# A change to a kernel

A Trainium2 kernel in raw Bass for eight cores. Each change is traced through the code before it is run; then its result is given, and at the end why.

## The inputs

From the reference program:

~~~python
kernel_name = 'mk_sandwich_d1_jaxref_1024_971cbe'
def setup_inputs(seed: int = 0):
    np.random.seed(seed)
    _w = jnp.asarray
    def _L0_attn_setup():
        import jax, jax.numpy as jnp
        import numpy as np
        B, N, D_IN, D_OUT = (4, 2048, 1024, 1024)
        key = jax.random.key(seed)
        k = jax.random.split(key, 6)
        x = jax.random.normal(k[0], (B, N, D_IN), dtype=jnp.float32)
        sc_in = 1.0 / np.sqrt(D_IN)
        sc_out = 1.0 / np.sqrt(D_OUT)
        W_spin = jax.random.uniform(k[1], (D_OUT, D_IN), jnp.float32, -sc_in, sc_in)
        b_spin = jax.random.uniform(k[2], (D_OUT,), jnp.float32, -sc_in, sc_in)
        W_global = jax.random.uniform(k[3], (D_OUT, D_OUT), jnp.float32, -sc_out, sc_out)
        W_J = jax.random.uniform(k[4], (D_OUT, D_OUT), jnp.float32, -sc_out, sc_out)
        beta = jnp.ones((1,), dtype=jnp.float32)
        return {'x': x, 'W_spin': W_spin, 'b_spin': b_spin, 'W_global': W_global, 'W_J': W_J, 'beta': beta}
    _L0_attn_in = _L0_attn_setup()
    def _L0_ffn_setup():
        import jax, jax.numpy as jnp
        import numpy as np
        DIM = 1024
        HIDDEN = 3072
        SCALE = 1.0 / 127.0
        def _dequant(w_int, dtype):
            return w_int.astype(dtype) * jnp.asarray(SCALE, dtype)
        key = jax.random.key(seed)
        k_x, k_g, k_u, k_d = jax.random.split(key, 4)
        x = jax.random.normal(k_x, (4, 2048, DIM), dtype=jnp.float32)
        w_gate = jax.random.randint(k_g, (HIDDEN, DIM), -127, 128, dtype=jnp.int32)
        w_up = jax.random.randint(k_u, (HIDDEN, DIM), -127, 128, dtype=jnp.int32)
        w_down = jax.random.randint(k_d, (DIM, HIDDEN), -127, 128, dtype=jnp.int32)
        return {'x': x, 'w_gate': w_gate, 'w_up': w_up, 'w_down': w_down}
    _L0_ffn_in = _L0_ffn_setup()
    _d = {
        "L0_attn_x": _L0_attn_in["x"],
        "L0_attn_W_spin": _L0_attn_in["W_spin"],
        "L0_attn_b_spin": _L0_attn_in["b_spin"],
        "L0_attn_W_global": _L0_attn_in["W_global"],
        "L0_attn_W_J": _L0_attn_in["W_J"],
        "L0_attn_beta": _L0_attn_in["beta"],
        "L0_ffn_w_gate": _L0_ffn_in["w_gate"],
        "L0_ffn_w_up": _L0_ffn_in["w_up"],
        "L0_ffn_w_down": _L0_ffn_in["w_down"],
    }
    _x0 = _d["L0_attn_x"]
    _d["L0_attn_x"] = jax.random.normal(jax.random.fold_in(jax.random.key(seed), 1), (4, 4096, 1024), dtype=_x0.dtype)
    del _x0
    return _d
~~~

## The kernel

This version passes the check below. Parts that the changes do not touch are left out, as marked.

~~~python
import numpy as np
from contextlib import ExitStack
import concourse.bass as bass
import concourse.mybir as mybir
from concourse.bass_utils import run_bass_kernel_spmd
F32 = mybir.dt.float32
BF16 = mybir.dt.bfloat16
I32 = mybir.dt.int32
AF = mybir.ActivationFunctionType
ALU = mybir.AluOpType
AX = mybir.AxisListType
P = 128
N = 4096
T = 2048
D = 1024
H = 3072
KC = D // P
HC = H // P
NT = N // P
NQ = T // P
NBLK = N // 512
EPS = 1e-5
INV32 = 1.0 / 32.0
EPS4 = EPS * 127.0 * 127.0
RSQRT_MAGIC = float(0x5F3759DF)
KB = 1024
XSLOTS = 8
XAHEAD = 6
PHASE_A = ([("s", 0, 0), ("s", 1, 0), ("s", 0, 1), ("s", 1, 1)]
# ... lines 30 to 32 left out
DONE = {(kind, b): 4 * pos + 4 for pos, (kind, b, h) in enumerate(PHASE_A)
        if h == 1}
N_GRP = 4 * len(PHASE_A)
NPT = 8
SCALED_BY = "dadaadad"
UNITS = [(0, 0), (1, 0), (0, 1), (1, 1), (0, 2), (1, 2), (0, 3), (1, 3)]
N_UNIT = len(UNITS)
NPAIR = HC // 2
STEPS = [(p_, q_) for p_ in range(1, NPAIR) for q_ in range(2)]
N_STEP = len(STEPS)
PRODUCTS = [(0, 4, 0), (0, 4, 1), (0, 1, 0), (0, 1, 1)]
# ... lines 44 to 50 left out
POSITION = {prod: n for n, prod in enumerate(PRODUCTS)}
def product_done(it, m, gu):
    return POSITION[(it, m, gu)] + 1
def build_program():
    nc = bass.Bass("TRN2", target_bir_lowering=False)
    x_d = nc.dram_tensor("x", [N, D], F32, kind="ExternalInput").ap()
    wspT_d = nc.dram_tensor("wspT", [D, D], F32, kind="ExternalInput").ap()
    wjT_d = nc.dram_tensor("wjT", [D, D], F32, kind="ExternalInput").ap()
    wglT_d = nc.dram_tensor("wglT", [D, D], F32, kind="ExternalInput").ap()
    bcol_d = nc.dram_tensor("b_col", [P, KC], F32, kind="ExternalInput").ap()
    beta_d = nc.dram_tensor("beta_col", [P, 1], F32, kind="ExternalInput").ap()
    wg_d = nc.dram_tensor("wg", [HC, P, KC, P], I32, kind="ExternalInput").ap()
    wu_d = nc.dram_tensor("wu", [HC, P, KC, P], I32, kind="ExternalInput").ap()
    wdT_d = nc.dram_tensor("wdT", [H, D], I32, kind="ExternalInput").ap()
    out_d = nc.dram_tensor("out", [T, D], F32, kind="ExternalOutput").ap()
    x1_d = nc.dram_tensor("x1_sc", [T, D], F32, kind="ExternalOutput").ap()
    x_t = x_d.rearrange("(k p) d -> k p d", p=P)
    x1_t = x1_d.rearrange("(k p) d -> k p d", p=P)
    out_t = out_d.rearrange("(k p) d -> k p d", p=P)
# ... lines 70 to 74 left out
    with ctx:
        def sem(name):
            return ctx.enter_context(nc.semaphore(name))
        def sems(name, n):
            return [sem(f"{name}{i}") for i in range(n)]
        d_x = sems("d_x", XSLOTS)
# ... lines 81 to 90 left out
        d_x1st = sems("d_x1st", 2)
        d_gu = [sems("d_gu0_", 2), sems("d_gu1_", 2)]
        d_wd = sems("d_wd", HC // 2)
        d_x1ld = sems("d_x1ld", 4)
        d_out = sems("d_out", 4)
        v_seq = sem("v_seq")
        l_id = sem("l_id")
        v_var0 = sem("v_var0")
# ... lines 99 to 112 left out
        v_hs = sem("v_hs")
        v_var4 = sem("v_var4")
        v_c4 = sem("v_c4")
        v_o = sem("v_o")
        a_h2 = sem("a_h2")
        a_warm = sem("a_warm")
        a_sd0 = sem("a_sd0")
        a_xn = sem("a_xn")
# ... lines 121 to 126 left out
        a_sl = sem("a_sl")
        a_sd4 = sem("a_sd4")
        a_out = sem("a_out")
        p_tr = sem("p_tr")
        p_grp = sem("p_grp")
        p_g = sem("p_g")
        p_qk = sem("p_qk")
        p_pv = sem("p_pv")
        p_gate = sem("p_gate")
        p_up = sem("p_up")
        p_m = sem("p_m")
        p_dn = sem("p_dn")
        l_sg = sem("l_sg")
        l_h = sem("l_h")
        l_e = sem("l_e")
        base = (nc.sbuf_base + 31) // 32 * 32
        def at(name, shape, dt, off):
            return nc.alloc_sbuf_tensor_at(name, shape, dt, offset=base + off)
        eT = [at("eT_0", [P, KC, 1024], BF16, 0),
# ... lines 146 to 174 left out
               for i in range(6)]
        silu_b, t_4, t_13 = tmp[0:2], tmp[2:4], tmp[4:6]
        h_act = at("h_act", [P, HC, T], BF16, 96 * KB)
        x1b = at("x1b", [P, 4, D], F32, 16 * KB)
        ob = [at(f"ob{i}", [P, D], F32, o * KB)
              for i, o in enumerate((47, 51, 70, 74))]
        wd_home = ([192 + 4 * i for i in range(3)]
                   + [56 + 4 * i for i in range(3)]
                   + [4 * i for i in range(4)] + [32, 36])
        wdT = [at(f"wdT{c}", [P, 2, D], BF16, wd_home[c] * KB)
               for c in range(HC // 2)]
        so = [204 * KB]
        def small(name, n):
            t = at(name, [P, n], F32, so[0])
            so[0] += (4 * n + 31) // 32 * 32
            return t
# ... lines 191 to 194 left out
        st6 = small("st6", 48)
# ... lines 196 to 215 left out
        ps = ctx.enter_context(nc.psum_tensor("ps", [P, 8, 512], F32))
        def bank(i):
            return ps[:, i, :]
        def bank2(i):
            return ps[:, i:i + 2, :].rearrange("p a f -> p (a f)")
        def tbank(i):
            return ps[:, i, :].bitcast(BF16)
        def tokens(tiles, t):
            return tiles[t // 8], slice((t % 8) * P, (t % 8 + 1) * P)
        def w_operand(s_, gu, m):
            raw, ext = wraw[s_], wsum[s_]
            return {1: ext[:, gu, 0, :], 2: ext[:, gu, 1, :],
                    3: raw[:, gu, 0, 0:512], 4: raw[:, gu, 1, 512:1024],
                    5: ext[:, gu, 2, :], 6: raw[:, gu, 1, 0:512],
                    7: raw[:, gu, 0, 512:1024]}[m]
        def x_operand(q, m):
            xt, u = xn2T[q], u_x[q]
            return {1: u[:, 0], 2: xt[:, 0:4, 0:512], 3: xt[:, 0:4, 512:1024],
                    4: xt[:, 4:8, 0:512], 5: xt[:, 4:8, 512:1024],
                    6: u[:, 1], 7: u[:, 2]}[m]
        def h_place(it, h, tb):
            p_, q = STEPS[it]
            c0 = (2 * q + tb) * 512
            return h_act[:, 2 * p_ + h, c0:c0 + 512]
        def step_bank(it, gu, w):
            return 4 * (it % 2) + 2 * gu + w
        def p_view(q):
            return S_sb[:, q, :].bitcast(BF16)[:, 0:1024]
        def scaled(k):
            e = SCALED_BY[k]
            return ({"d": v_xn, "a": a_xn}[e], SCALED_BY[:k + 1].count(e))
        ND0 = SCALED_BY.count("d")
        def pv_bank(t):
            return 6 if t < NQ - 1 else 2
        block = ctx.enter_context(nc.Block())
        def sync_prog(sp):
            def xn_transpose(k):
                b = k // 4
                sp.wait_ge(v_xn, ND0 + k - NPT + 1)
                if b >= 3:
                    sp.wait_ge(p_grp, DONE[("s", b - 3)])
                sp.dma_start_transpose(
                    out=xnT[b % 3][:, :, (k % 4) * P:(k % 4 + 1) * P],
                    in_=xn[:, k % XSLOTS, :]).then_inc(d_xnT[k % XSLOTS], 16)
            def x_load(k):
                old = k - XSLOTS
                if old >= NPT:
                    sp.wait_ge(v_xn, ND0 + old - NPT + 1)
                else:
                    sp.wait_ge(*scaled(old))
                sp.dma_start(out=xs[:, k % XSLOTS, :], in_=x_t[k]
                             ).then_inc(d_x[k % XSLOTS], 16)
# ... lines 268 to 307 left out
                            out=xt[:, :, cols], in_=xn2[:]
                            ).then_inc(d_xn2T, 16)
            def x1_load(t):
                if t < 4:
                    sp.wait_ge(p_m, len(PRODUCTS))
                    sp.wait_ge(d_x1st[t % 2], 16 * (NQ // 2))
                else:
                    sp.wait_ge(v_o, t - 3)
                sp.dma_start(out=x1b[:, t % 4, :], in_=x1_t[t]
                             ).then_inc(d_x1ld[t % 4], 16)
            for t in range(4):
                x1_load(t)
            for t in range(NQ):
                if t + 4 < NQ:
                    x1_load(t + 4)
                if t < NQ - 1:
                    sp.wait_ge(a_out, t + 1)
                    sp.dma_start(out=out_t[t], in_=ob[t % 4][:]
                                 ).then_inc(d_out[t % 4], 16)
            sp.wait_ge(v_o, NQ + 1)
            sp.dma_start(out=out_t[NQ - 1][:, 512:D], in_=ob[3][:, 512:D]
                         ).then_inc(d_out[3], 16)
            for i in range(4):
                sp.wait_ge(d_out[i], 16 * (NQ // 4) + (16 if i == 3 else 0))
            for i in range(2):
                sp.wait_ge(d_x1st[i], 16 * (NQ // 2))
        def pool_prog(gp):
# ... lines 335 to 360 left out
            def load_pair(p_):
                s_ = p_ % 2
                for i in range(2):
                    for gu, w_d in enumerate((wg_d, wu_d)):
                        gp.dma_start(
                            out=wraw[s_][:, gu, i, :].rearrange(
                                "p (k f) -> p k f", f=P),
                            in_=w_d[2 * p_ + i]).then_inc(d_gu[s_][i], 16)
            def load_wd(c):
                gp.dma_start(out=wdT[c][:], in_=wd_r[:, 2 * c:2 * c + 2, :]
                             ).then_inc(d_wd[c], 16)
            gp.wait_ge(v_g, 1)
            for t in range(1, NQ + 2):
# ... lines 374 to 395 left out
            for it, (p_, q) in enumerate(STEPS):
                nxt = p_ + 1
                if q == 0 and nxt < NPAIR:
                    if p_ == 1:
                        gp.wait_ge(p_up, N_UNIT)
                    else:
                        gp.wait_ge(p_m, product_done(it - 1, 6, 1))
                    load_pair(nxt)
                if (p_, q) == (3, 1):
# ... lines 405 to 409 left out
                if (p_, q) == (NPAIR - 1, 0):
                    gp.wait_ge(p_m, product_done(it - 1, 6, 1))
                    for c in range(3, 6):
                        load_wd(c)
                if (p_, q) == (NPAIR - 1, 1):
                    gp.wait_ge(p_m, product_done(it - 1, 6, 1))
                    for c in range(6, 8):
                        load_wd(c)
# ... lines 418 to 424 left out
                gp.tensor_tensor(out=h_place(it, 0, 1), in0=t_4[0][:],
                                 in1=t_4[1][:], op=ALU.mult
                                 ).then_inc(l_h, 1)
                gp.wait_ge(a_sl, 4 * it + 2)
                gp.wait_ge(v_c, 4 * it + 4)
                gp.tensor_tensor(out=h_place(it, 1, 0), in0=t_13[0][:],
                                 in1=t_13[1][:], op=ALU.mult
                                 ).then_inc(l_h, 1)
            for c in range(8, HC // 2):
                load_wd(c)
        def pe_prog(pe):
            def tile_transposes(k):
                pe.wait_ge(*scaled(k))
                for j in range(KC):
                    tr = pe.transpose(tbank(k)[:, j * P:(j + 1) * P],
                                      xn[:, k, j * P:(j + 1) * P], ident[:])
                tr.then_inc(p_tr, 1)
# ... lines 442 to 444 left out
            for pos, (kind, b, h) in enumerate(PHASE_A):
                w = wspT if kind == "s" else wjT
                b0 = 4 * (pos % 2)
                def moving(i):
                    if kind == "s":
                        return xnT[b % 3][:, i, :]
                    return s_FM[:, i, b * 512:(b + 1) * 512]
# ... lines 452 to 458 left out
                if (kind, b, h) in (("s", 0, 0), ("s", 0, 1), ("e", 0, 0)):
                    if pos >= 2:
                        pe.wait_ge(a_ev, 4 * (pos - 1))
                    for i in range(KC):
# ... lines 463 to 468 left out
                        for c in range(4):
# ... lines 470 to 473 left out
                            if i == KC - 1:
                                mm.then_inc(p_grp, 1)
                        if pos == 0 and i < 4:
                            tile_transposes(4 + i)
                    continue
                for c in range(4):
# ... lines 480 to 482 left out
                    for i in range(KC):
                        mm = pe.matmul(bank(b0 + c), w[:, i, o:o + P],
                                       moving(i), start=(i == 0),
                                       stop=(i == KC - 1))
                    mm.then_inc(p_grp, 1)
            def scores(t):
                e_t, cols = tokens(eT, t)
# ... lines 490 to 535 left out
            for n, (hb, tb) in enumerate(UNITS):
# ... lines 537 to 553 left out
                for j in range(KC):
                    mm = pe.matmul(bank(4 + n % 4),
                                   wraw[0][:, 1, hb, j * P:(j + 1) * P],
                                   xt[:, j, :],
                                   start=(j == 0), stop=(j == KC - 1))
                mm.then_inc(p_up, 1)
            for it, m, gu in PRODUCTS:
                p_, q = STEPS[it]
                s_ = p_ % 2
                if m == 4:
                    if it >= 2 and gu == 0:
                        pe.wait_ge(a_sl, 4 * (it - 2) + 3)
                    elif it >= 2:
                        pe.wait_ge(v_hs, 2 * (it - 2) + 1)
                    elif it == 1:
                        pe.wait_ge(v_h, N_UNIT)
# ... lines 570 to 593 left out
                for j in range(4):
# ... lines 595 to 598 left out
                    else:
                        mm = pe.matmul(dst, w[:, j * P:(j + 1) * P],
                                       xo[:, j, :], start=False,
                                       stop=(j == 3), skip_group_check=True)
                mm.then_inc(p_m, 1)
            def down(t, chunks):
                for nb in range(2):
                    for c in chunks:
                        if t == 0 and nb == 0 and c % 2 == 0:
                            pe.wait_ge(d_wd[c // 2], 16)
                        mm = pe.matmul(bank(2 * (t % 4) + nb),
                                       h_act[:, c, t * P:(t + 1) * P],
                                       wdT[c // 2][:, c % 2,
                                                   nb * 512:(nb + 1) * 512],
                                       start=(c == 0), stop=(c == HC - 1))
                    if c == HC - 1:
                        mm.then_inc(p_dn, 1)
            pe.wait_ge(v_h, N_UNIT)
            pe.wait_ge(a_sl, 4 * (N_STEP - 1))
            pe.wait_ge(v_hs, 2 * (N_STEP - 1))
            pe.wait_ge(l_h, 2 * (N_STEP - 1))
            for t in range(4):
                if t == 2:
                    pe.wait_ge(a_sl, 4 * N_STEP)
                    pe.wait_ge(v_hs, 2 * N_STEP)
                    pe.wait_ge(l_h, 2 * N_STEP)
                down(t, range(HC // 2))
            for t in range(4):
                down(t, range(HC // 2, HC))
            for t in range(4, NQ):
                pe.wait_ge(v_o, t - 3)
                down(t, range(HC))
        def act_prog(s):
            for k in range(XSLOTS):
                s.dma_start(out=xs[:, k, :], in_=x_t[k]).then_inc(d_x[k], 16)
# ... lines 634 to 637 left out
            def xnT_copy(k):
                s.wait_ge(p_tr, k + 1)
                s.copy(out=xnT[k // 4][:, :, (k % 4) * P:(k % 4 + 1) * P],
                       in_=tbank(k).rearrange("p (j f) -> p j f", f=P)
                       ).then_inc(a_xnT, 1)
            def sqrt0(k):
                s.wait_ge(v_var0, k + 1)
                s.activation(out=sd0[:, k:k + 1],
                             in_=mv0[:, 2 * k + 1:2 * k + 2],
                             func=AF.Sqrt, bias=eps_col[:]).then_inc(a_sd0, 1)
# ... lines 648 to 701 left out
            def m4_copy(it, gu):
                s.wait_ge(p_m, product_done(it, 4, gu))
                if it >= 1:
                    s.wait_ge(l_h, 2 * (it - 1) + 1)
                s.copy(out=t_4[gu][:], in_=bank(step_bank(it, gu, 0))
                       ).then_inc(a_cp, 1)
            def bank_silu(it, w):
                s.wait_ge(p_m, product_done(it, (7, 6)[w], 0))
                if it >= 1:
                    s.wait_ge(v_hs, 2 * (it - 1) + 1 + w)
                else:
                    s.wait_ge(v_h, N_UNIT)
                s.activation(out=silu_b[w][:], in_=bank(step_bank(it, 0, w)),
                             func=AF.Silu).then_inc(a_sl, 1)
            m4_copy(0, 0)
            m4_copy(0, 1)
            for it in range(N_STEP):
                for gu in range(2):
                    s.wait_ge(p_m, product_done(it, 3, gu))
                    if it >= 1:
                        s.wait_ge(l_h, 2 * (it - 1) + 2)
                    s.copy(out=t_13[gu][:], in_=bank(step_bank(it, gu, 1))
                           ).then_inc(a_cp, 1)
# ... lines 725 to 729 left out
                    if it + 1 < N_STEP:
                        m4_copy(it + 1, w)
                    bank_silu(it, w)
            for t in range(NQ):
                par = t % 2
                s.wait_ge(v_var4, t + 1)
                if t >= 2:
                    s.wait_ge(v_o, t - 1)
                s.activation(out=sd4[:, par:par + 1],
                             in_=mv4[:, 2 * par + 1:2 * par + 2],
                             func=AF.Sqrt, bias=eps4_col[:]).then_inc(a_sd4, 1)
                f1 = D if t < NQ - 1 else 512
                s.wait_ge(v_c4, t + 1)
                if t == NQ - 1:
                    s.wait_ge(d_out[3], 16 * (NQ // 4 - 1))
                    s.activation(out=ob[3][:, 512:D], in_=bank(7),
                                 func=AF.Identity, bias=c4[:, par:par + 1],
                                 scale=r4[:, par:par + 1]).then_inc(a_h2, 1)
                s.wait_ge(v_o, t + 1)
                s.activation(out=ob[t % 4][:, 0:f1], in_=ob[t % 4][:, 0:f1],
                             func=AF.Identity, bias=c4[:, par:par + 1],
                             scale=1.0).then_inc(a_out, 1)
            s.wait_ge(a_out, NQ)
            s.dma_start(out=out_t[NQ - 1][:, 0:512], in_=ob[3][:, 0:512]
                        ).then_inc(d_out[3], 16)
        def vec_prog(v):
            seq = [0]
            def mark(i):
                i.then_inc(v_seq, 1)
                seq[0] += 1
            def settle():
                v.wait_ge(v_seq, seq[0])
            def rsqrt(y, var, m, sq):
# ... lines 763 to 788 left out
            def stats0(k):
                o = 12 * (k % 4)
                v.wait_ge(d_x[k], 16)
                v.bn_stats(out=st6[:, o:o + 6], in_=xs[:, k, 0:512])
                mark(v.bn_stats(out=st6[:, o + 6:o + 12],
                                in_=xs[:, k, 512:1024]))
                settle()
                v.bn_aggr(out=mv0[:, 2 * k:2 * k + 2],
                          in_=st6[:, o:o + 12]).then_inc(v_var0, 1)
            def scale0(k):
                v.wait_ge(a_sd0, k + 1)
# ... lines 800 to 855 left out
            def scores_out(t, q):
                n = 4 * t + q
                v.wait_ge(p_qk, n + 1)
                if t >= 1:
                    v.wait_ge(d_pT[q], 16 * t)
                v.tensor_scalar(out=S_sb[:, q, :], in0=bank2(2 * (n % 3)),
                                scalar1=INV32, scalar2=None, op0=ALU.mult,
                                op1=ALU.max,
                                accum_out=mx[:, 4 * (t % 2) + q:
                                             4 * (t % 2) + q + 1]
                                ).then_inc(v_sev, 1)
            def row_max(t):
                v.wait_ge(v_sev, 4 * t + 4)
                v.tensor_reduce(out=nmx[:, t % 2:t % 2 + 1],
                                in_=mx[:, 4 * (t % 2):4 * (t % 2) + 4],
                                op=ALU.max, axis=AX.X, negate=True
                                ).then_inc(v_nmax, 1)
            def row_sum(t):
                c = slice(t % 2, t % 2 + 1)
                v.wait_ge(a_exp, 4 * t + 4)
                mark(v.tensor_reduce(out=rtot[:, c],
                                     in_=rs[:, 4 * (t % 2):4 * (t % 2) + 4],
                                     op=ALU.add, axis=AX.X))
                settle()
                mark(v.reciprocal(out=rinv[:, c], in_=rtot[:, c]))
            def field(u):
                settle()
                v.wait_ge(p_pv, 4 * u + 4)
                v.wait_ge(l_sg, u + 1)
                v.scalar_tensor_tensor(out=sg[:], in0=bank2(pv_bank(u)),
                                       scalar=rinv[:, u % 2:u % 2 + 1],
                                       in1=sg[:], op0=ALU.mult, op1=ALU.add
                                       ).then_inc(v_z, 1)
            def stats(src, o):
                v.bn_stats(out=st6[:, o:o + 6], in_=src[:, 0:512])
                mark(v.bn_stats(out=st6[:, o + 6:o + 12],
                                in_=src[:, 512:1024]))
                settle()
                mark(v.bn_aggr(out=mv[:, o // 6:o // 6 + 2],
                               in_=st6[:, o:o + 12]))
                settle()
            def ln1_stats(u):
                v.wait_ge(a_tanh, u + 1)
                stats(a_bf, 0)
            def ln1_apply(u):
                rsqrt(nw[:, 8:9], mv[:, 1:2], 1.0, 1)
                v.wait_ge(d_xr[u % 2], 16 * (u // 2 + 1))
                v.scalar_tensor_tensor(out=xr[:, u % 2, :], in0=a_bf[:],
                                       scalar=nw[:, 8:9],
                                       in1=xr[:, u % 2, :],
                                       op0=ALU.mult, op1=ALU.add
                                       ).then_inc(v_x1, 1)
                mark(v.scalar_tensor_tensor(out=c1[:, u:u + 1],
                                            in0=mv[:, 0:1], scalar=-1.0,
                                            in1=nw[:, 8:9], op0=ALU.mult,
                                            op1=ALU.mult))
            def ln2_stats(u):
                v.wait_ge(v_x1, u + 1)
                stats(xr[:, u % 2, :], 12)
            def ln2_apply(u):
                rsqrt(nw[:, 9:10], mv[:, 3:4], 127.0 * 127.0, 1)
                if u >= 1:
                    v.wait_ge(d_xn2T, 16 * u)
                v.tensor_scalar(out=xn2[:], in0=xr[:, u % 2, :],
                                scalar1=mv[:, 2:3], scalar2=nw[:, 9:10],
                                op0=ALU.subtract, op1=ALU.mult
                                ).then_inc(v_xn2, 1)
# ... lines 923 to 936 left out
            def h_mul(n):
                hb, tb = UNITS[n]
                v.wait_ge(a_silu, n + 1)
                v.wait_ge(p_up, n + 1)
                v.tensor_tensor(
                    out=h_act[:, hb, tb * 512:(tb + 1) * 512],
                    in0=silu_b[n % 2][:], in1=bank(4 + n % 4), op=ALU.mult
                    ).then_inc(v_h, 1)
# ... lines 945 to 982 left out
            def weight_sum(p_, i):
                s_ = p_ % 2
                raw, ext = wraw[s_], wsum[s_]
                a11, a12 = raw[:, :, 0, 0:512], raw[:, :, 0, 512:1024]
                a21, a22 = raw[:, :, 1, 0:512], raw[:, :, 1, 512:1024]
                for h in range(2):
                    v.wait_ge(d_gu[s_][h], 32 * (p_ // 2 + 1))
                if i in (1, 2):
                    in0, in1 = ((a11, a12), (a21, a22))[i - 1]
                    op = v.scalar_tensor_tensor(
                        out=ext[:, :, 3 - i, :], in0=in0, scalar=-1.0,
                        in1=in1, op0=ALU.mult, op1=ALU.subtract)
                else:
                    out, in0, in1, alu = {
                        0: (ext[:, :, 0, :], a11, a22, ALU.add),
                        3: (a12, a12, a22, ALU.subtract),
                        4: (a21, a21, a11, ALU.subtract)}[i]
                    op = v.tensor_tensor(out=out, in0=in0, in1=in1, op=alu)
                op.then_inc(v_ws, 1)
# ... lines 1002 to 1016 left out
            def first_product(it, gu):
                v.wait_ge(p_m, product_done(it, 1, gu))
                v.wait_ge(a_cp, 4 * it + 1 + gu)
                if it == 0:
                    v.wait_ge(a_silu, N_UNIT)
                elif it >= 2 and gu == 0:
                    v.wait_ge(a_sl, 4 * (it - 2) + 4)
                v.tensor_tensor(out=bank(step_bank(it, gu, 1)),
                                in0=bank(step_bank(it, gu, 0)),
                                in1=t_4[gu][:], op=ALU.subtract
                                ).then_inc(v_w, 1)
# ... lines 1028 to 1031 left out
            for it, (p_, q) in enumerate(STEPS):
                for n, (m, out) in enumerate(((5, t_4), (2, t_13))):
                    for gu in range(2):
                        v.wait_ge(l_e, 2 * it + 1 + gu)
                        v.wait_ge(p_m, product_done(it, m, gu))
                        if n == 1:
                            v.wait_ge(v_c, 4 * it + 1 + gu)
                        v.tensor_tensor(out=out[gu][:], in0=t_13[gu][:],
                                        in1=bank(step_bank(it, gu, n)),
                                        op=ALU.subtract).then_inc(v_c, 1)
                more = p_ + 1 < NPAIR
                if more and q == 1:
                    weight_sum(p_ + 1, 2)
                    weight_sum(p_ + 1, 3)
                v.wait_ge(a_sl, 4 * it + 3)
                v.wait_ge(p_m, product_done(it, 7, 1))
                v.tensor_tensor(out=h_place(it, 0, 0), in0=silu_b[0][:],
                                in1=bank(step_bank(it, 1, 0)), op=ALU.mult
                                ).then_inc(v_hs, 1)
                if it + 1 < N_STEP:
                    first_product(it + 1, 0)
                    first_product(it + 1, 1)
                v.wait_ge(a_sl, 4 * it + 4)
                v.wait_ge(p_m, product_done(it, 6, 1))
                v.tensor_tensor(out=h_place(it, 1, 1), in0=silu_b[1][:],
                                in1=bank(step_bank(it, 1, 1)), op=ALU.mult
                                ).then_inc(v_hs, 1)
                if more and q == 0:
                    weight_sum(p_ + 1, 0)
                    weight_sum(p_ + 1, 1)
                elif more:
                    weight_sum(p_ + 1, 4)
            for t in range(NQ):
                par = t % 2
                slot = t % 4
                o = 24 * par
                v.wait_ge(p_dn, 2 * t + 1)
                v.bn_stats(out=st6[:, o:o + 6], in_=bank(2 * slot))
                v.wait_ge(p_dn, 2 * t + 2)
                mark(v.bn_stats(out=st6[:, o + 6:o + 12],
                                in_=bank(2 * slot + 1)))
                settle()
                v.bn_aggr(out=mv4[:, 2 * par:2 * par + 2],
                          in_=st6[:, o:o + 12]).then_inc(v_var4, 1)
                v.wait_ge(v_var4, t + 1)
                mark(v.tensor_scalar(out=nm4[:, par:par + 1],
# ... lines 1078 to 1086 left out
                v.scalar_tensor_tensor(out=c4[:, par:par + 1],
                                       in0=r4[:, par:par + 1],
                                       scalar=nm4[:, par:par + 1],
                                       in1=c1[:, t:t + 1], op0=ALU.mult,
                                       op1=ALU.add).then_inc(v_c4, 1)
                v.wait_ge(d_x1ld[slot], 16 * (t // 4 + 1))
                if t >= 4:
                    v.wait_ge(d_out[slot], 16 * (t // 4))
                f1 = D if t < NQ - 1 else 512
                v.scalar_tensor_tensor(out=ob[slot][:, 0:f1],
                                       in0=bank2(2 * slot)[:, 0:f1],
                                       scalar=r4[:, par:par + 1],
                                       in1=x1b[:, slot, 0:f1],
                                       op0=ALU.mult, op1=ALU.add
                                       ).then_inc(v_o, 1)
            v.wait_ge(a_h2, 1)
            v.tensor_tensor(out=ob[3][:, 512:D], in0=ob[3][:, 512:D],
                            in1=x1b[:, 3, 512:D], op=ALU.add
                            ).then_inc(v_o, 1)
        block.sync(sync_prog)
        block.gpsimd(pool_prog)
# ... lines 1108 to 1111 left out
_NC_CACHE = None
def _get_nc():
    global _NC_CACHE
    if _NC_CACHE is None:
        _NC_CACHE = build_program()
    return _NC_CACHE
# ... lines 1118 to 1136 left out
    wdT = np.ascontiguousarray(wd.T)
# ... lines 1138 to 1158 left out
~~~

## The check

Each version is built for the chip and then run in the instruction-level simulator with its race detector on. The run must end, and the outputs must be finite and agree with the reference within bounds. A version can fail by a data race, a semaphore race, a deadlock, NaN or inf, wrong values, a read of memory that it has not written, or a refusal by the build. The simulator fills memory that was never written with NaN and refuses most reads of bytes that still belong to an earlier tile. The race detector takes semaphore waits and drains, with what follows from them, as order. Queue order serves between TensorE's matmuls and transposes, except in the row-tile case below; on another engine it does not order a compute instruction's write after an earlier compute instruction's read, whatever the distance. It also counts as data races, when nothing orders them, two engines on one PSUM bank and 32-partition quadrant, reads included; two matmuls from different row tiles of one tiling mode into one bank and quadrant; and two Pool instructions in which different Q7 cores both read or both write the same 16 partitions, the cores being counted from each operand's start partition. A wait on an engine's compute instruction covers its earlier compute instructions. Most reads of SBUF or PSUM bytes last written under another tensor's name are refused, padding included.

## Change 1, to the kernel above

~~~diff
--- before.py
+++ after.py
@@ -51,6 +51,12 @@
 POSITION = {prod: n for n, prod in enumerate(PRODUCTS)}
 def product_done(it, m, gu):
     return POSITION[(it, m, gu)] + 1
+NPLAIN = 4
+N_DPAIR = (NQ - NPLAIN) // 2
+HALF = HC // 2
+DORDER = [3, 4, 1, 5, 2, 7, 6]
+def dproduct_done(r, m):
+    return 7 * r + DORDER.index(m) + 1
 def build_program():
     nc = bass.Bass("TRN2", target_bir_lowering=False)
     x_d = nc.dram_tensor("x", [N, D], F32, kind="ExternalInput").ap()
@@ -91,8 +97,8 @@
         d_x1st = sems("d_x1st", 2)
         d_gu = [sems("d_gu0_", 2), sems("d_gu1_", 2)]
         d_wd = sems("d_wd", HC // 2)
-        d_x1ld = sems("d_x1ld", 4)
-        d_out = sems("d_out", 4)
+        d_x1ld = sems("d_x1ld", 2)
+        d_out = sems("d_out", 3)
         v_seq = sem("v_seq")
         l_id = sem("l_id")
         v_var0 = sem("v_var0")
@@ -114,6 +120,9 @@
         v_var4 = sem("v_var4")
         v_c4 = sem("v_c4")
         v_o = sem("v_o")
+        v_b = sem("v_b")
+        v_as = sem("v_as")
+        v_f = sem("v_f")
         a_h2 = sem("a_h2")
         a_warm = sem("a_warm")
         a_sd0 = sem("a_sd0")
@@ -127,6 +136,7 @@
         a_sl = sem("a_sl")
         a_sd4 = sem("a_sd4")
         a_out = sem("a_out")
+        a_dc = sem("a_dc")
         p_tr = sem("p_tr")
         p_grp = sem("p_grp")
         p_g = sem("p_g")
@@ -135,10 +145,14 @@
         p_gate = sem("p_gate")
         p_up = sem("p_up")
         p_m = sem("p_m")
+        p_k0 = sem("p_k0")
         p_dn = sem("p_dn")
+        p_d = sem("p_d")
         l_sg = sem("l_sg")
         l_h = sem("l_h")
         l_e = sem("l_e")
+        l_as = sem("l_as")
+        l_de = sem("l_de")
         base = (nc.sbuf_base + 31) // 32 * 32
         def at(name, shape, dt, off):
             return nc.alloc_sbuf_tensor_at(name, shape, dt, offset=base + off)
@@ -175,9 +189,14 @@
                for i in range(6)]
         silu_b, t_4, t_13 = tmp[0:2], tmp[2:4], tmp[4:6]
         h_act = at("h_act", [P, HC, T], BF16, 96 * KB)
-        x1b = at("x1b", [P, 4, D], F32, 16 * KB)
+        x1b = at("x1b", [P, 2, D], F32, 16 * KB)
         ob = [at(f"ob{i}", [P, D], F32, o * KB)
-              for i, o in enumerate((47, 51, 70, 74))]
+              for i, o in enumerate((24, 28, 80))]
+        wds = {6: at("wds6", [P, HALF, 512], BF16, 40 * KB),
+               1: at("wds1", [P, HALF, 512], BF16, 68 * KB),
+               7: at("wds7", [P, HALF, 512], BF16, 84 * KB)}
+        c_3 = at("c_3", [P, 512], F32, 52 * KB)
+        c_4 = at("c_4", [P, 512], F32, 54 * KB)
         wd_home = ([192 + 4 * i for i in range(3)]
                    + [56 + 4 * i for i in range(3)]
                    + [4 * i for i in range(4)] + [32, 36])
@@ -239,6 +258,22 @@
             return h_act[:, 2 * p_ + h, c0:c0 + 512]
         def step_bank(it, gu, w):
             return 4 * (it % 2) + 2 * gu + w
+        def h_half(half, t):
+            return h_act[:, HALF * half:HALF * (half + 1),
+                         t * P:(t + 1) * P]
+        def h_operand(r, m):
+            a, b = NPLAIN + 2 * r, NPLAIN + 2 * r + 1
+            return {1: h_half(0, 2 * r), 2: h_half(1, 2 * r),
+                    5: h_half(0, 2 * r + 1), 3: h_half(0, a),
+                    4: h_half(1, b), 6: h_half(0, b), 7: h_half(1, a)}[m]
+        def wd_operand(m, c):
+            lo, hi = wdT[c // 2][:, c % 2], wdT[HALF // 2 + c // 2][:, c % 2]
+            if m in wds:
+                return wds[m][:, c, :]
+            return {2: lo[:, 0:512], 3: lo[:, 512:D], 4: hi[:, 0:512],
+                    5: hi[:, 512:D]}[m]
+        def dbank(r, name):
+            return bank(4 * (r % 2) + "ZXYW".index(name))
         def p_view(q):
             return S_sb[:, q, :].bitcast(BF16)[:, 0:1024]
         def scaled(k):
@@ -308,27 +343,27 @@
                             out=xt[:, :, cols], in_=xn2[:]
                             ).then_inc(d_xn2T, 16)
             def x1_load(t):
-                if t < 4:
+                if t < 2:
                     sp.wait_ge(p_m, len(PRODUCTS))
                     sp.wait_ge(d_x1st[t % 2], 16 * (NQ // 2))
                 else:
-                    sp.wait_ge(v_o, t - 3)
-                sp.dma_start(out=x1b[:, t % 4, :], in_=x1_t[t]
-                             ).then_inc(d_x1ld[t % 4], 16)
-            for t in range(4):
+                    sp.wait_ge(v_o, t - 1)
+                sp.dma_start(out=x1b[:, t % 2, :], in_=x1_t[t]
+                             ).then_inc(d_x1ld[t % 2], 16)
+            for t in range(2):
                 x1_load(t)
             for t in range(NQ):
-                if t + 4 < NQ:
-                    x1_load(t + 4)
+                if t + 2 < NQ:
+                    x1_load(t + 2)
                 if t < NQ - 1:
                     sp.wait_ge(a_out, t + 1)
-                    sp.dma_start(out=out_t[t], in_=ob[t % 4][:]
-                                 ).then_inc(d_out[t % 4], 16)
+                    sp.dma_start(out=out_t[t], in_=ob[t % 3][:]
+                                 ).then_inc(d_out[t % 3], 16)
             sp.wait_ge(v_o, NQ + 1)
-            sp.dma_start(out=out_t[NQ - 1][:, 512:D], in_=ob[3][:, 512:D]
-                         ).then_inc(d_out[3], 16)
-            for i in range(4):
-                sp.wait_ge(d_out[i], 16 * (NQ // 4) + (16 if i == 3 else 0))
+            sp.dma_start(out=out_t[NQ - 1][:, 512:D], in_=ob[0][:, 512:D]
+                         ).then_inc(d_out[0], 16)
+            for i in range(3):
+                sp.wait_ge(d_out[i], 16 * (NQ // 3) + (32 if i == 0 else 0))
             for i in range(2):
                 sp.wait_ge(d_x1st[i], 16 * (NQ // 2))
         def pool_prog(gp):
@@ -432,6 +467,26 @@
                                  ).then_inc(l_h, 1)
             for c in range(8, HC // 2):
                 load_wd(c)
+            def a_sum(r):
+                a, b = NPLAIN + 2 * r, NPLAIN + 2 * r + 1
+                if r < 2:
+                    gp.wait_ge(p_dn, NPLAIN + 2 * r + 2)
+                else:
+                    gp.wait_ge(p_d, 7 * (r - 1))
+                gp.tensor_tensor(out=h_operand(r, 5), in0=h_half(0, a),
+                                 in1=h_half(1, a), op=ALU.add
+                                 ).then_inc(l_as, 1)
+                gp.wait_ge(l_as, 2 * r + 1)
+                gp.tensor_tensor(out=h_half(1, a), in0=h_half(1, a),
+                                 in1=h_half(1, b), op=ALU.subtract
+                                 ).then_inc(l_as, 1)
+            a_sum(0)
+            for r in range(N_DPAIR):
+                gp.wait_ge(a_dc, 3 * r + 2)
+                gp.tensor_tensor(out=c_4[:], in0=c_4[:], in1=c_3[:],
+                                 op=ALU.add).then_inc(l_de, 1)
+                if r + 1 < N_DPAIR:
+                    a_sum(r + 1)
         def pe_prog(pe):
             def tile_transposes(k):
                 pe.wait_ge(*scaled(k))
@@ -601,33 +656,69 @@
                                        xo[:, j, :], start=False,
                                        stop=(j == 3), skip_group_check=True)
                 mm.then_inc(p_m, 1)
-            def down(t, chunks):
-                for nb in range(2):
-                    for c in chunks:
-                        if t == 0 and nb == 0 and c % 2 == 0:
-                            pe.wait_ge(d_wd[c // 2], 16)
-                        mm = pe.matmul(bank(2 * (t % 4) + nb),
-                                       h_act[:, c, t * P:(t + 1) * P],
-                                       wdT[c // 2][:, c % 2,
-                                                   nb * 512:(nb + 1) * 512],
-                                       start=(c == 0), stop=(c == HC - 1))
-                    if c == HC - 1:
-                        mm.then_inc(p_dn, 1)
+            def down(t, nb, half):
+                for c in range(HALF * half, HALF * (half + 1)):
+                    if t == 0 and nb == 0 and c % 2 == 0:
+                        pe.wait_ge(d_wd[c // 2], 16)
+                    mm = pe.matmul(bank(2 * t + nb),
+                                   h_act[:, c, t * P:(t + 1) * P],
+                                   wdT[c // 2][:, c % 2,
+                                               nb * 512:(nb + 1) * 512],
+                                   start=(c == 0), stop=(c == HC - 1))
+                return mm
             pe.wait_ge(v_h, N_UNIT)
             pe.wait_ge(a_sl, 4 * (N_STEP - 1))
             pe.wait_ge(v_hs, 2 * (N_STEP - 1))
             pe.wait_ge(l_h, 2 * (N_STEP - 1))
-            for t in range(4):
+            for t in range(NPLAIN):
                 if t == 2:
                     pe.wait_ge(a_sl, 4 * N_STEP)
                     pe.wait_ge(v_hs, 2 * N_STEP)
                     pe.wait_ge(l_h, 2 * N_STEP)
-                down(t, range(HC // 2))
-            for t in range(4):
-                down(t, range(HC // 2, HC))
-            for t in range(4, NQ):
-                pe.wait_ge(v_o, t - 3)
-                down(t, range(HC))
+                down(t, 0, 0)
+                mm = down(t, 1, 0)
+            mm.then_inc(p_k0, 1)
+            for nb in range(2):
+                for t in range(NPLAIN):
+                    down(t, nb, 1).then_inc(p_dn, 1)
+            for r in range(N_DPAIR):
+                for m in DORDER:
+                    if m == 3:
+                        pe.wait_ge(v_o, 2 * r + 1)
+                        if r == 0:
+                            pe.wait_ge(v_b, 24)
+                    elif m == 4:
+                        pe.wait_ge(v_o, 2 * r + 2)
+                        if r == 0:
+                            pe.wait_ge(v_b, 30)
+                    elif m == 1:
+                        pe.wait_ge(v_as, 3 * r + 1)
+                    elif m == 5:
+                        pe.wait_ge(a_dc, 3 * r + 1)
+                        pe.wait_ge(l_as, 2 * r + 1)
+                    elif m == 2:
+                        pe.wait_ge(a_dc, 3 * r + 2)
+                        pe.wait_ge(v_as, 3 * r + 2)
+                    elif m == 7:
+                        pe.wait_ge(v_f, 2 * r + 1)
+                        pe.wait_ge(l_as, 2 * r + 2)
+                    else:
+                        pe.wait_ge(v_f, 2 * r + 2)
+                        pe.wait_ge(v_as, 3 * r + 3)
+                    ho = h_operand(r, m)
+                    dst = dbank(r, {1: "Z", 7: "Z", 3: "X", 5: "X", 4: "Y",
+                                    2: "Y", 6: "W"}[m])
+                    for c in range(HALF):
+                        if m in (3, 4, 1):
+                            mm = pe.matmul(dst, ho[:, c, :], wd_operand(m, c),
+                                           start=(c == 0),
+                                           stop=(c == HALF - 1))
+                        else:
+                            mm = pe.matmul(dst, ho[:, c, :], wd_operand(m, c),
+                                           start=False,
+                                           stop=(c == HALF - 1),
+                                           skip_group_check=True)
+                    mm.then_inc(p_d, 1)
         def act_prog(s):
             for k in range(XSLOTS):
                 s.dma_start(out=xs[:, k, :], in_=x_t[k]).then_inc(d_x[k], 16)
@@ -730,7 +821,7 @@
                     if it + 1 < N_STEP:
                         m4_copy(it + 1, w)
                     bank_silu(it, w)
-            for t in range(NQ):
+            def ln_sqrt(t):
                 par = t % 2
                 s.wait_ge(v_var4, t + 1)
                 if t >= 2:
@@ -738,20 +829,57 @@
                 s.activation(out=sd4[:, par:par + 1],
                              in_=mv4[:, 2 * par + 1:2 * par + 2],
                              func=AF.Sqrt, bias=eps4_col[:]).then_inc(a_sd4, 1)
+            def ln_out(t):
+                par = t % 2
                 f1 = D if t < NQ - 1 else 512
                 s.wait_ge(v_c4, t + 1)
                 if t == NQ - 1:
-                    s.wait_ge(d_out[3], 16 * (NQ // 4 - 1))
-                    s.activation(out=ob[3][:, 512:D], in_=bank(7),
+                    s.wait_ge(d_out[0], 16 * (NQ // 3))
+                    s.activation(out=ob[0][:, 512:D], in_=bank(7),
                                  func=AF.Identity, bias=c4[:, par:par + 1],
                                  scale=r4[:, par:par + 1]).then_inc(a_h2, 1)
                 s.wait_ge(v_o, t + 1)
-                s.activation(out=ob[t % 4][:, 0:f1], in_=ob[t % 4][:, 0:f1],
+                s.activation(out=ob[t % 3][:, 0:f1], in_=ob[t % 3][:, 0:f1],
                              func=AF.Identity, bias=c4[:, par:par + 1],
                              scale=1.0).then_inc(a_out, 1)
+            def copy_3(r):
+                s.wait_ge(p_d, dproduct_done(r, 3))
+                if r >= 1:
+                    s.wait_ge(v_f, 2 * r - 1)
+                s.copy(out=c_3[:], in_=dbank(r, "X")).then_inc(a_dc, 1)
+            def copy_4(r):
+                s.wait_ge(p_d, dproduct_done(r, 4))
+                if r >= 1:
+                    s.wait_ge(v_f, 2 * r)
+                s.copy(out=c_4[:], in_=dbank(r, "Y")).then_inc(a_dc, 1)
+            def copy_1(r):
+                s.wait_ge(p_d, dproduct_done(r, 1))
+                s.copy(out=dbank(r, "W"), in_=dbank(r, "Z")
+                       ).then_inc(a_dc, 1)
+            for t in range(2):
+                ln_sqrt(t)
+                ln_out(t)
+            ln_sqrt(2)
+            copy_3(0)
+            ln_out(2)
+            copy_4(0)
+            ln_sqrt(3)
+            copy_1(0)
+            ln_out(3)
+            for r in range(N_DPAIR):
+                a, b = NPLAIN + 2 * r, NPLAIN + 2 * r + 1
+                ln_sqrt(a)
+                ln_out(a)
+                ln_sqrt(b)
+                if r + 1 < N_DPAIR:
+                    copy_3(r + 1)
+                ln_out(b)
+                if r + 1 < N_DPAIR:
+                    copy_4(r + 1)
+                    copy_1(r + 1)
             s.wait_ge(a_out, NQ)
-            s.dma_start(out=out_t[NQ - 1][:, 0:512], in_=ob[3][:, 0:512]
-                        ).then_inc(d_out[3], 16)
+            s.dma_start(out=out_t[NQ - 1][:, 0:512], in_=ob[0][:, 0:512]
+                        ).then_inc(d_out[0], 16)
         def vec_prog(v):
             seq = [0]
             def mark(i):
@@ -1061,15 +1189,51 @@
                     weight_sum(p_ + 1, 1)
                 elif more:
                     weight_sum(p_ + 1, 4)
-            for t in range(NQ):
+            def wd_sum(n, i):
+                lo, hi = wdT[i], wdT[HALF // 2 + i]
+                b11, b12 = lo[:, :, 0:512], lo[:, :, 512:D]
+                b21, b22 = hi[:, :, 0:512], hi[:, :, 512:D]
+                v.wait_ge(d_wd[i], 16)
+                if n != 6:
+                    v.wait_ge(d_wd[HALF // 2 + i], 16)
+                if n == 3:
+                    v.wait_ge(p_k0, 1)
+                    v.wait_ge(v_b, 6)
+                if n == 4:
+                    v.wait_ge(v_b, 18)
+                    v.wait_ge(p_dn, NPLAIN)
+                rows = slice(2 * i, 2 * i + 2)
+                out, in0, in1, alu = {
+                    6: (wds[6][:, rows, :], b11, b12, ALU.add),
+                    1: (wds[1][:, rows, :], b11, b22, ALU.add),
+                    7: (wds[7][:, rows, :], b21, b22, ALU.add),
+                    3: (b12, b12, b22, ALU.subtract),
+                    4: (b21, b21, b11, ALU.subtract)}[n]
+                v.tensor_tensor(out=out, in0=in0, in1=in1, op=alu
+                                ).then_inc(v_b, 1)
+            def h_sum(r, m):
+                a, b = NPLAIN + 2 * r, NPLAIN + 2 * r + 1
+                if r < 2:
+                    v.wait_ge(p_dn, NPLAIN + 2 * r + 2)
+                else:
+                    v.wait_ge(p_d, 7 * (r - 1))
+                if m == 6:
+                    v.wait_ge(v_as, 3 * r + 2)
+                in0, in1, alu = {
+                    1: (h_half(0, a), h_half(1, b), ALU.add),
+                    2: (h_half(0, b), h_half(1, b), ALU.add),
+                    6: (h_half(0, b), h_half(0, a), ALU.subtract)}[m]
+                v.tensor_tensor(out=h_operand(r, m), in0=in0, in1=in1, op=alu
+                                ).then_inc(v_as, 1)
+            def ln3(t, waits):
                 par = t % 2
                 slot = t % 4
                 o = 24 * par
-                v.wait_ge(p_dn, 2 * t + 1)
-                v.bn_stats(out=st6[:, o:o + 6], in_=bank(2 * slot))
-                v.wait_ge(p_dn, 2 * t + 2)
-                mark(v.bn_stats(out=st6[:, o + 6:o + 12],
-                                in_=bank(2 * slot + 1)))
+                for i, (sem_, n, half) in enumerate(waits):
+                    v.wait_ge(sem_, n)
+                    bn = v.bn_stats(out=st6[:, o + 6 * i:o + 6 * i + 6],
+                                    in_=bank(2 * slot + half))
+                mark(bn)
                 settle()
                 v.bn_aggr(out=mv4[:, 2 * par:2 * par + 2],
                           in_=st6[:, o:o + 12]).then_inc(v_var4, 1)
@@ -1089,19 +1253,62 @@
                                        scalar=nm4[:, par:par + 1],
                                        in1=c1[:, t:t + 1], op0=ALU.mult,
                                        op1=ALU.add).then_inc(v_c4, 1)
-                v.wait_ge(d_x1ld[slot], 16 * (t // 4 + 1))
-                if t >= 4:
-                    v.wait_ge(d_out[slot], 16 * (t // 4))
+                v.wait_ge(d_x1ld[t % 2], 16 * (t // 2 + 1))
+                if t >= 3:
+                    v.wait_ge(d_out[t % 3], 16 * (t // 3))
                 f1 = D if t < NQ - 1 else 512
-                v.scalar_tensor_tensor(out=ob[slot][:, 0:f1],
+                v.scalar_tensor_tensor(out=ob[t % 3][:, 0:f1],
                                        in0=bank2(2 * slot)[:, 0:f1],
                                        scalar=r4[:, par:par + 1],
-                                       in1=x1b[:, slot, 0:f1],
+                                       in1=x1b[:, t % 2, 0:f1],
                                        op0=ALU.mult, op1=ALU.add
                                        ).then_inc(v_o, 1)
+            def ln3_plain(t):
+                ln3(t, ((p_dn, t + 1, 0), (p_dn, NPLAIN + t + 1, 1)))
+            v.wait_ge(p_m, len(PRODUCTS))
+            v.wait_ge(l_h, 2 * N_STEP)
+            v.wait_ge(v_hs, 2 * N_STEP)
+            for i in range(HALF // 2):
+                wd_sum(6, i)
+            for i in range(HALF // 2):
+                wd_sum(1, i)
+                wd_sum(7, i)
+            for i in range(HALF // 2):
+                wd_sum(3, i)
+            for i in range(HALF // 2):
+                wd_sum(4, i)
+            ln3_plain(0)
+            ln3_plain(1)
+            for m in (1, 2, 6):
+                h_sum(0, m)
+            ln3_plain(2)
+            ln3_plain(3)
+            for r in range(N_DPAIR):
+                a, b = NPLAIN + 2 * r, NPLAIN + 2 * r + 1
+                for n, (m, c_out, add, acc) in enumerate(
+                        ((5, c_3, "X", "Z"), (2, c_4, "Y", "W"))):
+                    v.wait_ge(l_de, r + 1)
+                    v.wait_ge(p_d, dproduct_done(r, m))
+                    mark(v.tensor_tensor(out=c_out[:], in0=c_4[:],
+                                         in1=dbank(r, add),
+                                         op=ALU.subtract))
+                    settle()
+                    v.wait_ge(a_dc, 3 * r + 3)
+                    v.tensor_tensor(out=dbank(r, acc), in0=dbank(r, acc),
+                                    in1=c_out[:], op=ALU.add
+                                    ).then_inc(v_f, 1)
+                if r + 1 < N_DPAIR:
+                    h_sum(r + 1, 1)
+                ln3(a, ((p_d, dproduct_done(r, 5), 1),
+                        (p_d, dproduct_done(r, 7), 0)))
+                ln3(b, ((p_d, dproduct_done(r, 2), 0),
+                        (p_d, dproduct_done(r, 6), 1)))
+                if r + 1 < N_DPAIR:
+                    h_sum(r + 1, 2)
+                    h_sum(r + 1, 6)
             v.wait_ge(a_h2, 1)
-            v.tensor_tensor(out=ob[3][:, 512:D], in0=ob[3][:, 512:D],
-                            in1=x1b[:, 3, 512:D], op=ALU.add
+            v.tensor_tensor(out=ob[0][:, 512:D], in0=ob[0][:, 512:D],
+                            in1=x1b[:, 1, 512:D], op=ALU.add
                             ).then_inc(v_o, 1)
         block.sync(sync_prog)
         block.gpsimd(pool_prog)
~~~

### Trace

1. Hunks in order.
- Constants: NPLAIN=4, N_DPAIR=6, HALF=12, DORDER, dproduct_done.
- Semaphores: d_x1ld 4→2, d_out 4→3; new v_b, v_as, v_f, a_dc, p_k0, p_d, l_as, l_de.
- SBUF: x1b 2 slots, ob 3 buffers; new wds6, wds1, wds7, c_3, c_4.
- Helpers h_half, h_operand, wd_operand, dbank (banks 4·(r%2)+Z,X,Y,W).
- sync_prog: x1 ring 2, out ring 3.
- pool_prog: a_sum; c_4 += c_3.
- pe_prog: tiles 0-3 plain, then six Strassen pairs.
- act_prog: ln_sqrt, ln_out, copy_3, copy_4, copy_1.
- vec_prog: wd_sum, h_sum, ln3, the combine loop, the tail.

2. SBUF, KiB from base. x1b 16-24; ob 24-28, 28-32, 80-84; wds6 40-52; c_3 52-54; c_4 54-56; wds1 68-80; wds7 84-96; wdT at 192-204, 56-68, 0-16, 32-40; h_act 96-192. The new tensors are disjoint. The homes of tmp, wraw, wsum, xn2T and u_x are left out. The first wds writes follow `p_m>=len(PRODUCTS)`, `l_h>=2*N_STEP`, `v_hs>=2*N_STEP`, which close the matmuls and the tmp users of the gate/up phase. ob is first written later on the same engine; c_3 and c_4 follow p_d.

3. Arithmetic. A11=h0(a), A12=h1(a), A21=h0(b), A22=h1(b). M1=(A11+A22)(B11+B22), M2=(A21+A22)B11, M3=A11(B12−B22), M4=A22(B21−B11), M5=(A11+A12)B22, M6=(A21−A11)(B11+B12), M7=(A12−A22)(B21+B22); the operand tables agree. X=M3+M5=C12, Y=M4+M2=C21. c_4=M4+M3. First combine: c_3=M4+M3−X=M4−M5; Z=M1+M4−M5, plus M7 gives C11. Second: c_4=M3−M2; W=M1+M3−M2, plus M6 gives C22. Tile a uses slot a%4: r=0 slot 0 banks 0,1 (Z,X), b slot 1 banks 2,3 (Y,W); r=1 banks 4-7; r=5 b=15 has W=bank(7), as the tail reads. The algebra holds. The extra bf16 rounding of operand sums is of unknown size against the bounds.

4. Written-bits. Does W accumulate, being seeded by ScalarE? The Trainium skill, "PSUM — Partial Sum Buffer", states that engine writes leave the bits alone and a matmul without first_mm adds where a bit is set. Banks 3 and 7 were fully written by the plain `down` groups (t=1, nb=1; t=3, nb=1), and no later start=True hits them; first_mm clears only its own bank. The bits stay set, so M6 adds. Z, X, Y are set by their own start groups.

5. Plain counts. p_dn: nb=0 gives 1..4, nb=1 gives 5..8. ln3_plain waits t+1 and 5+t. wd_sum(3) overwrites lo[512:D] after p_k0 (all half-0 matmuls) and v_b>=6 (the wds6 readers). It reads b22, which PE only reads. wd_sum(4) overwrites hi[0:512] after p_dn>=4 and v_b>=18 (wds7 readers). v_b totals 6+12+6+6=30; PE waits 24 for M3 and 30 for M4, which also covers wds1, wds6, wds7.

6. Scratch in h_act. Pair r writes tile 2r (both halves) and 2r+1 half 0. r=0 waits p_dn>=6 (tiles 0,1 done), r=1 p_dn>=8. r=2 overwrites tiles 4,5 after p_d>=7, the end of pair 0; r=5 tiles 10,11 after p_d>=28, the end of pair 3. The vector and Pool reads of those tiles in pair r−2 are covered by PE's v_as and l_as waits. In-place writes: h0(b) by h_sum 6 waits v_as>=3r+2, and PE reads h0(b) only in M6. h1(a) by Pool waits l_as>=2r+1 on its own read; vector never reads h1(a). h_sum 6 reads h0(a) and Pool reads h1(b): nothing writes those in that pair. h_act writers are covered for Pool through p_dn.

7. Pool neighbours. All operands start at partition 0 with 128 partitions, so each core keeps its 16. Does `c_4 += c_3` follow its writers? a_dc>=3r+2 covers copy_3 and copy_4; a_dc order is 3,4,1 in every round.

8. c_3 and c_4 reuse. Vector writes c_3 after l_de>=r+1, Pool's read. The second combine writes c_4 in place after `settle()` on the first read. copy_3(r+1) waits v_f>=2r+1, the last read of c_3; copy_4(r+1) waits v_f>=2r+2.

9. PSUM conflicts. X: copy_3 after M3; M5 waits a_dc>=3r+1; vector reads after dproduct_done(r,5). Y likewise with 3r+2. Z: copy_1 reads after M1; the vector add waits a_dc>=3r+3; M7 waits v_f>=2r+1; bn_stats waits M7. W: is copy_1's write ordered after tile b−4's reads? It waits M1(r), issued after PE's wait v_o>=2r+2 before M4; tile b−4=2r+1 increments v_o to 2r+2. Closed. M3 into X waits v_o>=2r+1 (tile 2r), and M1 into Z follows it on TensorE. M6 waits v_f>=2r+2. In the tail, ScalarE reads bank 7 after v_c4>=16, which follows the bn_stats, while vector reads `[:, 0:512]`, bank 6. Each vector op has one PSUM input.

10. Output ring. Tile t waits d_out[t%3]>=16·(t//3): t=3 needs 16 (tile 0), t=14 needs 64, t=15 needs 80 (tiles 0,3,6,9,12). ScalarE waits 16·5=80. Final: slot 0 80+32=112, slots 1 and 2 five stores, 80. x1: tile t waits 16·(t//2+1); load t waits v_o>=t−1, tile t−2's read; tile 15 is slot 1. Each store on a slot follows the wait for the previous one through v_o and a_out. The two tail DMAs share d_out[0], and only the total is waited.

11. Deadlock, first round. Vector: wd_sums, ln3(0), ln3(1), h_sum(0), ln3(2) needs sqrt(2), issued before copy_3(0). copy_3(0) needs M3: v_o>=1, v_b>=24, met. ln_out(2) needs v_o>=3; d_x1ld for tile 2 needs v_o>=1. copy_4(0) needs M4, v_o>=2. ln3(3) needs sqrt(3) after copy_4(0), and d_out[0]>=16: sync order is load 2, store 0, load 3 (v_o>=2), store 1; available. copy_1(0) needs M1, v_as>=1. Progress holds.

12. Deadlock, steady state. Vector round r needs l_de r+1, from copies 3 and 4, and M5(r), needing l_as from a_sum(r), issued after the previous c_4 add with p_d>=7(r−1). M2(r) needs v_as>=3r+2, issued at the end of round r−1. h_sum(r+1,1) needs p_d>=7r, past. ln3(a) needs M7, ln3(b) M6; ScalarE gives sqrt(a), out(a), sqrt(b), then copy_3(r+1). M3(r+1) follows M6(r) and v_o>=2r+3, past. ln_out(b) sits after copy_3(r+1), and vector finishes ln3(b) without it. d_out for tile t needs store t−3; sync issues it after load t−1, needing v_o>=t−2, past. v_as order per pair is 1,2,6, matching 3r+1..3r+3. No cycle appears.

13. Remaining. sd4, mv4, c4 by parity: ln3(t) rewrites c4[par], read by ln_out(t−2); ScalarE issues ln_out(t−2) before ln_sqrt(t), and a vector wait on a_sd4 would cover it, but that part of ln3 is left out; the ScalarE order among these is unchanged. h_sum(r+1,2) reads h0(b), last written long before; h_sum 6 writes h0(b) after the v_as wait. a_sum's second op reads h1(b) while vector reads it too, SBUF reads only. wd_sum(4) reads b11, never overwritten; wd_sum(3) at i=0 follows wds7 writes on disjoint bytes.

14. Weighing. No certain fault was found. The riskiest access is ScalarE's write of W followed by M6 without start, closed by the set bits from the plain groups and by `pe.wait_ge(v_o, 2 * r + 2)` and `pe.wait_ge(v_f, 2 * r + 2)`. Residual risks are overlap with unprinted buffers and bf16 rounding. The forecast is a pass.

Verdict before the run: it passes the check (chance of passing: 72 in 100).

### Result

The version passed the check. It also gave the right result on a Trainium2 chip.

## Why change 1 passed

A near version failed with a data race:

~~~text
RaceCondition: Single-core race (core 0)
WRITE(wds7_85) without proper synchronization with prior op READ(tmp0_72) which is DVE instruction #1121, but this WRITE is only synchronized with DVE instructions through #1120.
Prior Instruction I-10682 : DVE TensorTensor out=[dt.bfloat16@h_act_78_set+46080:[[49152, 128], [1, 512]]] in=[dt.float32@tmp0_72_set:[[512, 128], [1, 512]], dt.float32@ps_set+3072:[[4096, 128], [1, 512]]] op=AluOpType.mult  update:S[v_hs]++1
[cut]
~~~

From that version to this one:

~~~diff
--- before.py
+++ after.py
@@ -1199,5 +1199,7 @@
                 if n == 3:
                     v.wait_ge(p_k0, 1)
+                    v.wait_ge(v_b, 6)
                 if n == 4:
+                    v.wait_ge(v_b, 18)
                     v.wait_ge(p_dn, NPLAIN)
                 rows = slice(2 * i, 2 * i + 2)
@@ -1216,4 +1218,6 @@
                 else:
                     v.wait_ge(p_d, 7 * (r - 1))
+                if m == 6:
+                    v.wait_ge(v_as, 3 * r + 2)
                 in0, in1, alu = {
                     1: (h_half(0, a), h_half(1, b), ALU.add),
@@ -1264,4 +1268,5 @@
             v.wait_ge(p_m, len(PRODUCTS))
             v.wait_ge(l_h, 2 * N_STEP)
+            v.wait_ge(v_hs, 2 * N_STEP)
             for i in range(HALF // 2):
                 wd_sum(6, i)
~~~

The weak spot was the reuse of SBUF bytes. `wds7` is new, at `84 * KB`, and the near version's message shows that it lies over `tmp0`, which is `silu_b[0]` by `silu_b, t_4, t_13 = tmp[0:2], tmp[2:4], tmp[4:6]`.

The prior access, I-10682, reads `tmp0` and PSUM, writes `h_act` and increments `v_hs`. This matches the multiply into `h_place(it, 0, 0)`, likely of the last step. The racing write is `wd_sum(7, i)`, on the same engine.

The rule comes from the check's description: outside TensorE, queue order does not order a compute instruction's write after an earlier compute instruction's read, whatever the distance. The two older waits do not reach that read. `p_m` counts TensorE's products and `l_h` counts Pool's multiplies, and the message says the write was synchronized only through #1120 while the read is #1121.

`v.wait_ge(v_hs, 2 * N_STEP)` closes it. N_STEP is 22, each step increments `v_hs` twice, so 44 is the last multiply, and the wait stands before the first `wd_sum`. In the kernel before the change `wds7` did not exist.

The Trainium skill, "VectorE: DVE Perf Modes", measures stale data for a same-engine read after a write; it does not say this for a write after a read. The near version on the chip: not run.

The trace in hindsight. Step 2 decided it by quoting `v_hs>=2*N_STEP` as closing "the tmp users of the gate/up phase". It rested on left-out lines: the home of `tmp` is not printed, so the step covered the overlap without knowing that `wds7` lies over `tmp0`. Step 13 also rested on left-out lines of `ln3`. Step 14 ranked the seeded W bank as riskiest and left "overlap with unprinted buffers" as a residual, though that is where the near version broke. The result settles both residuals: no overlap was refused, and the bf16 operand sums stayed within bounds. The chip run supports step 4 on accumulation into banks 3 and 7.

To carry over. When a change places a new SBUF tensor over bytes of an earlier phase, list every last reader of those bytes and check that the first write follows a wait or an explicit drain that covers each one, including a compute reader on the writing engine itself.
